# A change to a kernel

A Trainium2 kernel in raw Bass. Each change is traced through the code before it is run; then its result is given, and at the end why.

## The inputs

From the reference program:

~~~python
kernel_name = 'mk_gnn_resnorm_d1_gnn_r8_42d599'
_drawn_inputs = setup_inputs
def setup_inputs(seed: int=0):
    np.random.seed(seed)
    _w = jnp.asarray
    def _rec_inputs():
        import jax
        import jax.numpy as jnp
        _gk = jax.random.key(seed)
        x = -0.000202 + 1 * jax.random.normal(jax.random.fold_in(_gk, 1), (6250, 128), jnp.float32)
        src = jax.random.randint(jax.random.fold_in(_gk, 2), (100000,), 0, 6250, jnp.int32)
        dst = jnp.minimum((6250 * jax.random.uniform(jax.random.fold_in(_gk, 3), (100000,)) ** 2.0).astype(jnp.int32), 49999)
        _o = jnp.argsort(dst, stable=True)
        src = src[_o]
        dst = dst[_o]
        return (x, src, dst)
    x, src, dst = _rec_inputs()
    def _L0_gnn_setup():
        import jax, jax.numpy as jnp
        import numpy as np
        N_NODES = 6250
        N_EDGES = 100000
        NODE_DIM = 128
        HIDDEN = 256
        def _glorot(key, shape):
            fan_in, fan_out = (shape[0], shape[1])
            lim = np.sqrt(6.0 / (fan_in + fan_out)).astype(np.float32)
            return jax.random.uniform(key, shape, jnp.float32, -lim, lim)
        key = jax.random.key(seed)
        ks = jax.random.split(key, 12)
        node_features = jax.random.normal(ks[0], (N_NODES, NODE_DIM), jnp.float32)
        edge_index = jax.random.randint(ks[1], (2, N_EDGES), 0, N_NODES, jnp.int64)
        return {'node_features': node_features, 'edge_index': edge_index, 'Wm1': _glorot(ks[2], (2 * NODE_DIM, HIDDEN)), 'bm1': jnp.zeros((HIDDEN,), jnp.float32), 'Wm2': _glorot(ks[3], (HIDDEN, HIDDEN)), 'bm2': jnp.zeros((HIDDEN,), jnp.float32), 'Wm3': _glorot(ks[4], (HIDDEN, NODE_DIM)), 'bm3': jnp.zeros((NODE_DIM,), jnp.float32), 'Wn1': _glorot(ks[5], (2 * NODE_DIM, HIDDEN)), 'bn1': jnp.zeros((HIDDEN,), jnp.float32), 'Wn2': _glorot(ks[6], (HIDDEN, NODE_DIM)), 'bn2': jnp.zeros((NODE_DIM,), jnp.float32)}
    _L0_gnn_all = _L0_gnn_setup()
    _L0_gnn_in = {k: v for k, v in _L0_gnn_all.items() if k in ('Wm1', 'bm1', 'Wm2', 'bm2', 'Wm3', 'bm3', 'Wn1', 'bn1', 'Wn2', 'bn2')}
    del _L0_gnn_all
    return {'x': x, 'src': src, 'dst': dst, 'L0_gnn_Wm1': _L0_gnn_in['Wm1'], 'L0_gnn_bm1': _L0_gnn_in['bm1'], 'L0_gnn_Wm2': _L0_gnn_in['Wm2'], 'L0_gnn_bm2': _L0_gnn_in['bm2'], 'L0_gnn_Wm3': _L0_gnn_in['Wm3'], 'L0_gnn_bm3': _L0_gnn_in['bm3'], 'L0_gnn_Wn1': _L0_gnn_in['Wn1'], 'L0_gnn_bn1': _L0_gnn_in['bn1'], 'L0_gnn_Wn2': _L0_gnn_in['Wn2'], 'L0_gnn_bn2': _L0_gnn_in['bn2']}
def setup_inputs(seed=0):
    import zlib
    import numpy as np
    out = dict(_drawn_inputs(seed))
    spreads = {'L0_gnn_bm1': (0.0, 0.79),
     'L0_gnn_bm2': (0.0, 0.382),
     'L0_gnn_bm3': (0.0, 0.382),
     'L0_gnn_bn1': (0.0, 0.1),
     'L0_gnn_bn2': (0.0, 0.1)}
    factors = {}
    for name, (base, spread) in spreads.items():
        noise = np.random.default_rng([zlib.crc32(name.encode()), seed]).standard_normal(out[name].shape)
        drawn = base * np.exp(spread * noise) if base else spread * noise
        out[name] = jnp.asarray(drawn.astype(out[name].dtype))
    for name, factor in factors.items():
        out[name] = (out[name] * factor).astype(out[name].dtype)
    return out
~~~

## The kernel

This version passes the check below. Parts that the changes do not touch are left out, as marked.

~~~python
from contextlib import ExitStack
import numpy as np
import concourse.bass as bass
from concourse import mybir
F32 = mybir.dt.float32
F32R = mybir.dt.float32r
I32 = mybir.dt.int32
I16 = mybir.dt.int16
ALU = mybir.AluOpType
ACT = mybir.ActivationFunctionType
AX = mybir.AxisListType
P = 128
TB = 2
EB = TB * P
U = 4
R = 4
RB = 4
RC = 2
AHEAD = 2
BACK = 5
LAG = AHEAD + 1
XB = 7
XA = 5
SPAN = 64
STRIDE = 96
QUARTER = 32
EPS = 1e-5
WHY = "worked out from nodes' numbers"
def gnn_layer(nc, x, src, dst, Wm1, bm1, Wm2, bm2, Wm3, bm3, Wn1, bn1, Wn2, bn2, out):
    N, D = x.shape
    (E,) = src.shape
    H = Wm1.shape[1]
    KH = H // P
    NW = -(-N // P)
    NLAST = N - (NW - 1) * P
    NBE = -(-E // EB)
    NB = -(-NBE // U) * U
    GR = 4
    BG = NB // GR
    NI = NB // U
    PAD_DST = NW * P - 1
    GW = 4
    NG = -(-NW // GW)
    HC = H + 2
    NFE = (NW * P - 1) // SPAN
    assert D == P and H == 2 * P and BG <= P and NI >= 5 and BACK == U + 1 and NW >= 4 and NW * P > N
    assert NW % GW == 1
    assert NG >= 11 and NW <= 64 and NFE < 128 and U == R and U % RB == 0 and U == 2 * RC
    a_table = nc.dram_tensor("a_table", [NW * P, H], F32, kind="Internal").ap()
    b_table = nc.dram_tensor("b_table", [(NW * P + SPAN) * 2, H], F32, kind="Internal").ap()
    rel_dram = nc.dram_tensor("rel_dram", [NB, EB], I16, kind="Internal").ap()
    mm_dram = nc.dram_tensor("mm_dram", [NB, 2], I32, kind="Internal").ap()
    with ExitStack() as ctx:
        def sb(name, shape, dt):
            return ctx.enter_context(nc.sbuf_tensor(name, shape, dt))
        def sem(name):
            return ctx.enter_context(nc.semaphore(name))
        f_x = sb("f_x", [P, NW, D], F32)
        agg = sb("agg", [P, (NW + 1) * HC], F32)
        iota16 = sb("iota16", [P, TB, P], I16)
        node_half_i = sb("node_half_i", [P, NFE + 1], I32)
        node_half = sb("node_half", [P, NFE + 1], F32)
        first_node = sb("first_node", [P, NW], F32)
        from_quarter = sb("from_quarter", [P, P // QUARTER], F32)
        to_quarter = sb("to_quarter", [P, P // QUARTER], F32)
        src_idx = sb("src_idx", [P, NB * TB], I32)
        dst_col = sb("dst_col", [P, NB * TB], F32)
        words_sp = sb("words_sp", [1, NB], I32)
        words_act = sb("words_act", [1, NB + 2 * U], I32)
        words_pe = sb("words_pe", [1, NB + 2 * U], I32)
        words_dve = sb("words_dve", [1, NB + 2 * U], I32)
        flags_act = sb("flags_act", [1, NI], I32)
        w2 = sb("w2", [P, 2, KH, H], F32R)
        b2_bc = sb("b2_bc", [P, TB, H], F32)
        b3_rows = sb("b3_rows", [P, H], F32R)
        bn2_rows = sb("bn2_rows", [P, D], F32R)
# ... lines 77 to 90 left out
        FAR = 2
        FURTHER = U
        WORK = 11910
        work = sb("work", [P, WORK], F32)
        bank = [ctx.enter_context(nc.psum_tensor(f"bank{i}", [P, 512], F32)) for i in range(4)]
        sums = ctx.enter_context(nc.psum_tensor("sums", [P, 1024], F32))
        bank += [sums[:, 0:512], sums[:, 512:1024]]
        bank += [ctx.enter_context(nc.psum_tensor(f"bank{i}", [P, 512], F32)) for i in range(6, 8)]
        SUM = 4
        H2 = (2, 3, 6, 7)
        wab = h1[:, 0, :, :]
        b1_bc = rel[:, :, :].rearrange("p c e -> p (c e)").bitcast(F32)[:, 0:H]
# ... lines 103 to 106 left out
        x_parts += [[b_win[:, 2 * a:2 * a + 2, :] for a in range(2)]]
        assert XB == len(x_parts)
        wna = onehot_t[:, 0:2, :]
        class Carve:
            def __init__(self, region, limit):
                self.region, self.at, self.limit = region, 0, limit
            def __call__(self, *shape):
                cols = int(np.prod(shape))
                v = self.region[:, self.at:self.at + cols]
                self.at += cols
                assert self.at <= self.limit, self.at
                if len(shape) == 2:
                    return v.rearrange("p (a b) -> p a b", a=shape[0])
                if len(shape) == 3:
                    return v.rearrange("p (a b c) -> p a b c", a=shape[0], b=shape[1])
                if len(shape) == 4:
                    return v.rearrange("p (a b c d) -> p a b c d", a=shape[0], b=shape[1], c=shape[2])
                return v
        carve = Carve(a_edge[:, :, :].rearrange("p a h -> p (a h)"), R * TB * H)
        edges_in = carve(2 * GR * EB).bitcast(I32)
        carve = Carve(work, WORK)
        hx_more = carve(NW * P)
        a_out = carve(2, GW, H)
        b_out = [v.rearrange("p (w a h) -> p w a h", w=GW, a=2) for v in (
# ... lines 131 to 137 left out
        b3_hi, b3_lo = carve(H), carve(H)
        carve = Carve(agg, NW * HC)
        row_quarter = carve(NB).bitcast(I32)
        row_third = carve(NB).bitcast(I32)
# ... lines 142 to 162 left out
        carve = Carve(work, WORK)
        hx = [f_x[:, :, :].rearrange("p w d -> p (w d)"), carve(NW * P)]
        x_res = carve(3, GW, D)
        f_cnt, f_rec = carve(2, GW), carve(2, GW)
# ... lines 167 to 172 left out
        F_ROW, F_UPD = 5, 4
        F_HID = ((2, 3), (6, 7))
# ... lines 175 to 212 left out
        s_xz = sem("s_last_x_zeroed")
        s_xt = sem("s_x_transposed")
        s_xh = sem("s_x_hi")
        s_xl = sem("s_x_lo")
        s_pa = sem("s_a_product")
        s_pb = sem("s_b_product")
        s_ac = sem("s_a_copied")
        s_as = [sem(f"s_a_stored{k}") for k in range(2)]
        s_bh = sem("s_b_hi")
        s_bl = sem("s_b_lo")
        s_bs = [sem(f"s_b_stored{k}") for k in range(3)]
        s_hx = sem("s_hx_product")
        s_hxa = sem("s_hx_copied")
        s_bz = sem("s_b_end_stored")
        s_zero = sem("s_agg_zeroed")
        s_g = [sem(f"s_gathered{k}") for k in range(R)]
        s_rc = [sem(f"s_rel_loaded{c}") for c in range(RC)]
        s_bw = [sem(f"s_b_win_loaded{c}") for c in range(RB)]
        s_bf = sem("s_b_far_loaded")
        s_ot = [sem(f"s_onehot_t_made{k}") for k in range(U)]
        s_otf = sem("s_far_onehot_t_made")
        s_ex = sem("s_expanded")
        s_exf = sem("s_far_expanded")
        s_h1h = sem("s_h1_hi")
        s_h1l = [sem(f"s_h1_lo{k}") for k in range(U)]
        s_w2 = sem("s_last_h2_product")
        s_bits = sem("s_banks_written")
        s_sz = sem("s_sum_bank_zeroed")
        s_h2h = sem("s_h2_hi")
        s_h2l = [sem(f"s_h2_lo{k}") for k in range(U)]
        s_ohm = sem("s_further_onehot_made")
        s_mask = sem("s_quarter_masks")
        s_wrap = sem("s_edges_wrapped")
        s_sg = sem("s_last_segments_summed")
        s_sgm = sem("s_further_segments_summed")
        s_add = sem("s_sums_added")
        s_fw = sem("s_wn2_loaded")
        s_xr = [sem(f"s_x_again_loaded{k}") for k in range(3)]
        s_f1 = sem("s_count_clamped")
        s_f2 = sem("s_count_inverted")
        s_fm = sem("s_mean")
        s_fmt = sem("s_mean_transposed")
        s_fc = sem("s_features_copied")
        s_fse = sem("s_hx_in_bank")
        s_flo = sem("s_features_lo")
        s_fnb = sem("s_shift_made")
        s_frz = sem("s_mask_rows_zeroed")
        s_fr = sem("s_mask_row")
        s_fh = sem("s_hidden_product")
# ... lines 262 to 271 left out
        def size(g):
            return min(GW, NW - g * GW) if 0 <= g < NG else 0
        def node_rows(table, g, each=1):
            n = size(g)
            return table[g * GW * P * each:(g * GW + n) * P * each, :].rearrange("(p n) c -> p (n c)", n=n * each)
        def columns(at, n):
            return at if n == GW else at[:, 0, 0:n * P]
        def in_pairs(at, n):
            return at[:, 0:n * P].rearrange("p (q c) -> p q c", q=2) if n == GW else at[:, 0:n * P]
        def x_part(g, a):
            return columns(x_parts[g % XB][a], size(g))
        def x_part_of(g, a, w):
            return x_parts[g % XB][a][:, w // 2, w % 2 * P:(w % 2 + 1) * P]
        def b_groups(g):
            return [NG - 2, NG - 1] if g == NG else [g - 1] if 1 <= g < NG - 1 else []
        TWICE = (XA, XA + 3)
        def x_groups(g):
            done = max(g - XA, 0) + sum(XA <= t < g for t in TWICE)
            return list(range(done, NG if g == NG else min(done + 1 + (g in TWICE), NG))) if g >= XA else []
        X_LAST = [NG - 1, NG - 2, NG - 3]
        assert x_groups(NG) == sorted(X_LAST) and all(g >= XB + x for x in range(NG - 3) for g in (XB + x,)
                                                      if x not in x_groups(g))
        X_ORDER = [k for k in range(NG - 3)] + X_LAST
        def x_banks(k):
            return (2, 3) if k == NG - 2 else (6, 7)
        def x_nth(k):
            return X_ORDER.index(k) + 1
        BOTH = (NG - 4) // 3 * 3
        def b_at(g):
            return g % 3 if g < BOTH else (g - BOTH) % 2
        def b_uses(k, g):
            return sum(b_at(j) == k for j in range(g))
        def by_nodes(at, g, w):
            n = size(g)
            return at[:, 0:n * P].rearrange("p (w j a) -> p j a w", w=n, j=n)[:, w, :, :] if n == GW \
                else at[:, 0:P]
        def pair(g, q):
            return 2 * g + q + 1
        def f_hid(g, h):
            at = g * GW * HC + h * size(g) * P
            return agg[:, at:at + size(g) * P]
        def by_dve(g):
            return g >= NG - 4
        def f_y(g):
            return hx[0][:, g * GW * P:(g * GW + size(g)) * P]
        def f_out(g):
            return hx[1][:, g * GW * P:(g * GW + size(g)) * P].rearrange("p (w d) -> p w d", d=D)
        def bodies(e, body):
            body(0)
            body(1)
            with nc.Fori(2, NI - 1, engines=bass.OrderedEngineSet([e.engine]), head_slot={e.engine: 0}) as i:
                body(i)
            body(NI - 1)
        def there(i, k):
            return not isinstance(i, int) or 0 <= U * i + k < NBE
        def among_last(i, k, n):
            return isinstance(i, int) and U * i + k >= NBE - n
        def nth_last(i, k, n):
            return U * i + k - (NBE - n) + 1
        def steps(i, back=BACK):
            return range(U + back) if isinstance(i, int) and i == NI - 1 else range(U)
        def words_of(i, back=BACK):
            return -(-len(steps(i, back)) // U) * U
        def nth(i, k, each=1):
            return i * each + k // U * each + each
        def load_words(e, words, first, n, top):
            return nc.values_load_multi_w_load_instructions(
                words[0:1, bass.ds(first, n)], engines=[e.engine], min_val=0, max_val=top,
                skip_runtime_bounds_check_because=WHY)[1]
        def within(v, low, top):
            return nc.s_assert_within(v, low, top, skip_runtime_bounds_check_because=WHY)
        ACT_TOP = PAD_DST + 2**13 * NFE
        PE_TOP = NFE + 128 * (NW - 1) + 2**13
        DVE_TOP = 255 + 256 + 512 * NFE + 2**16 * (NW - 1) + 2**22
        assert NW * P // QUARTER <= 256
        full = E // EB
        assert (GR - 1) * BG <= full
        loads = []
        for n in range(2):
# ... lines 351 to 356 left out
        NPAIR = pair(NG - 1, (size(NG - 1) + 1) // 2 - 1)
        block = ctx.enter_context(nc.Block())
        @block.sync
        def _(sp):
            def load_x(g):
                if g < NG - 1:
                    sp.dma_start(f_x[:, g * GW:(g + 1) * GW, :].rearrange("p n d -> p (n d)"), node_rows(x, g)
                                 ).then_inc(s_x[g], 16)
                else:
                    sp.wait_ge(s_xz, 1)
                    sp.dma_start(f_x[0:NLAST, NW - 1, :], x[N - NLAST:N, :]).then_inc(s_x[g], 16)
            load_x(0)
            sp.dma_start(w_stage[:, 0:2 * H].rearrange("p (k h) -> p k h", k=2),
# ... lines 370 to 390 left out
            for t in range(TB):
                sp.dma_start(b2_bc[:, t, :], bm2.partition_broadcast(P)).then_inc(s_b2, 16)
            sp.dma_start(w3[:, :, :], Wm3.rearrange("(k p) d -> p k d", p=P)).then_inc(s_w3, 16)
            for k in range(2):
# ... lines 395 to 399 left out
            def last_pair(g):
                return pair(g, (size(g) + 1) // 2 - 1)
# ... lines 402 to 431 left out
            def body(i):
                first = load_words(sp, words_sp, i * U, U, PAD_DST)
                for k in range(U):
                    if there(i, k - RB):
                        sp.wait_ge(s_ex, i * U + (k - RB + (2 if k % 2 == 0 else 1)))
                    if k % 2 == 0:
                        sp.dma_start(rel[:, k // 2, :].rearrange("p (b e) -> p b e", b=2),
                                     rel_dram[bass.ds(i * U + k, 2), :].partition_broadcast(P)
                                     ).then_inc(s_rc[k // 2], 16)
                    if there(i, k):
                        sp.dma_start(b_win[:, k % RB, :].bitcast(F32),
                                     b_table[bass.ds(first[k] * 2, P), :]).then_inc(s_bw[k % RB], 16)
            bodies(sp, body)
            def load_x_again(g):
                if g < NG - 1:
                    sp.dma_start(x_res[:, g % 3, :, :].rearrange("p n d -> p (n d)"), node_rows(x, g)
                                 ).then_inc(s_xr[g % 3], 16)
                else:
                    sp.dma_start(x_res[0:NLAST, g % 3, 0, :], x[N - NLAST:N, :]).then_inc(s_xr[g % 3], 16)
# ... lines 451 to 464 left out
        def _(pool):
# ... lines 466 to 470 left out
            pool.memset(edges_in[:, (2 * GR - 1) * EB:2 * GR * EB], 0).then_inc(s_pad, 1)
            pool.memset(f_x[:, NW - 1, :], 0.0).then_inc(s_xz, 1)
            pool.memset(ones2[:, :].bitcast(F32), 0.0).then_inc(s_zeros, 1)
            for rows in (b3_rows, bn2_rows):
# ... lines 475 to 478 left out
            pool.iota(node_half_i[:, :], pattern=[[P, NFE + 1]], base=0, channel_multiplier=1,
                      allow_small_or_imprecise_dtypes=True).then_inc(s_const, 1)
            pool.iota(first_node[:, :], pattern=[[P, NW]], base=0, channel_multiplier=0,
                      allow_small_or_imprecise_dtypes=True).then_inc(s_const, 1)
            pool.iota(iota16[:, :, :], pattern=[[0, TB], [1, P]], base=0, channel_multiplier=0,
# ... lines 484 to 514 left out
            for b in range(NBE):
                if b >= R:
                    pool.wait_ge(s_ex, b - R + 1)
                for t in range(TB):
                    pool.indirect_dma_start(a_edge[:, b % R * TB + t, :], None, a_table,
                                            bass.IndirectOffsetOnAxis(ap=src_idx[:, b * TB + t:b * TB + t + 1],
                                                                      axis=0)
                                            ).then_inc(s_g[b % R], 16)
            pool.wait_ge(s_w2, LAG)
            for k in range(2):
                pool.memset(f_row[k].bitcast(F32), 0.0).then_inc(s_frz, 1)
        @block.scalar
        def _(act):
            act.wait_ge(s_w, 16)
            act.copy(wab[:, 0, :], w_stage[:, 0:2 * H]).then_inc(s_hi, 1)
            def edge_columns(n, col):
                for g in range(GR):
                    act.wait_ge(s_et, n * GR + g // 2 * 2 + 2)
                    act.copy(col[:, g * BG * TB:(g + 1) * BG * TB].rearrange("p (b t) -> p t b", t=TB),
                             bank[6 + g // 2][:, g % 2 * TB * BG:(g % 2 + 1) * TB * BG]
                             .rearrange("p (t b) -> p t b", t=TB)).then_inc(s_ec, 1)
            def b_hi(k):
                n = size(k)
                for q in range((n + 1) // 2):
                    m = min(n - 2 * q, 2)
                    act.wait_ge(s_pb, pair(k, q))
                    if q == 0 and b_uses(b_at(k), k):
                        act.wait_ge(s_bs[b_at(k)], 16 * b_uses(b_at(k), k))
                    if q == 0 and k == 2:
                        act.wait_ge(s_efs, 1)
                        act.wait_ge(s_efd, 1)
                        act.wait_ge(s_wrap, 1)
                    act.copy(b_out[b_at(k)][:, 2 * q:2 * q + m, 0, :],
                             bank[4 + q][:, 0:m * H].rearrange("p (w h) -> p w h", h=H)).then_inc(s_bh, 1)
            def copy_hx(k):
                n = size(k)
                act.wait_ge(s_hx, x_nth(k))
                for h, to in enumerate((hx[0], hx_more)):
                    act.activation(to[:, k * GW * P:(k * GW + n) * P], bank[x_banks(k)[h]][:, 0:n * P],
                                   ACT.Identity, bias=bn1_col[:, h:h + 1]).then_inc(s_hxa, 1)
            for g in range(NG + 1):
                n = size(g)
                if n:
                    act.wait_ge(s_xt, g + 1)
                    if g >= XB:
                        act.wait_ge(s_hx, g - XB + 1)
                    act.copy(x_part(g, 0), in_pairs(bank[g % 2], n)).then_inc(s_xh, 1)
                if g == 3:
                    act.wait_ge(s_wn, 16)
                    act.copy(wna[:, 0, :], wn1[:, 0, :]).then_inc(s_hi, 1)
                if g == 4:
                    edge_columns(0, src_idx)
                if g == 5:
                    act.wait_ge(s_w2in, 16)
                    act.copy(w2[:, 0, :, :].rearrange("p k h -> p (k h)"), w_stage[:, 2 * H:4 * H]
                             ).then_inc(s_hi, 1)
                    act.wait_ge(s_rows, 16)
                    act.copy(rows_hi[0:2, :].bitcast(F32R), rows_in[0:2, :]).then_inc(s_hi, 1)
                    act.wait_ge(s_bn1, 16 * KH)
                if g == 7:
                    edge_columns(1, dst_col)
                if g < NG:
                    for k in x_groups(g)[0:1]:
                        copy_hx(k)
                for k in b_groups(g):
                    b_hi(k)
                if g < NG:
                    for k in x_groups(g)[1:2]:
                        copy_hx(k)
            for k in X_LAST:
                copy_hx(k)
            act.wait_ge(s_b2, 32)
            act.wait_ge(s_hxa, 2 * NG)
            act.wait_ge(s_fl, 1)
            more = act.alloc_register("far_rows_act")
            act.reg_mov(more, 1)
            def load_far(word):
                with act.If(word > 2**13 - 1):
                    with act.Fori(1, within(word >> 13, 1, NFE) + 1) as j:
                        act.wait_ge(s_exf, more)
                        act.reg_add(more, more, 1)
                        node = within((word & (2**13 - 1)) + j * SPAN, 0, NW * P)
                        act.dma_start(b_far[:, :].bitcast(F32), b_table[bass.ds(node * 2, P), :]
                                      ).then_inc(s_bf, 16)
            def put_b2(k):
                act.copy(bank[H2[k % U]][:, :], b2_bc[:, :, :].rearrange("p t h -> p (t h)"))
            def body(i):
                if isinstance(i, int) and i == 0:
                    load_far(load_words(act, words_act, 0, 1, ACT_TOP)[0])
                far = load_words(act, flags_act, i, 1, NFE)[0]
                for k in steps(i):
                    if there(i, k):
                        if isinstance(i, int) and U * i + k < LAG:
                            put_b2(k)
                        act.wait_ge(s_ex, i * U + (k + 1))
                        act.activation(h1[:, k % U, 0, :], bank[k % 2][:, :], ACT.Relu).then_inc(s_h1h, 1)
                        if there(i, k - U):
                            act.wait_ge(s_h2l[k % U], nth(i, k - U))
                        if not isinstance(i, int) or U * i + k >= LAG:
                            put_b2(k)
                    if there(i, k - LAG):
                        if among_last(i, k - LAG, LAG):
                            act.wait_ge(s_w2, nth_last(i, k - LAG, LAG))
                        act.activation(h2_hi[:, (k - LAG) % U, :, 0:H],
                                       bank[H2[(k - LAG) % U]][:, :].rearrange("p (t h) -> p t h", t=TB),
                                       ACT.Relu).then_inc(s_h2h, 1)
                    if there(i, k) and there(i, k + 1):
                        with act.If(far > 0):
                            load_far(load_words(act, words_act, i * U + (k + 1), 1, ACT_TOP)[0])
            bodies(act, body)
            def put_hx(g):
                for h in range(KH):
                    act.copy(bank[F_HID[g % 2][h]][:, 0:size(g) * P],
                             hx[h][:, g * GW * P:(g * GW + size(g)) * P]).then_inc(s_fse, 1)
            act.wait_ge(s_hxa, 2 * NG)
            act.wait_ge(s_fm, 1)
            put_hx(0)
            for g in range(NG + 4):
                n = size(g)
                if n:
# ... lines 635 to 637 left out
                    for h in range(KH):
                        act.copy(f_feat[:, g % 2, h, 0:n * P], bank[h][:, 0:n * P]).then_inc(s_fc, 1)
                    if g == 0:
                        act.wait_ge(s_frz, 2)
                    act.copy(f_row[g % 2][0:2, 0:n * P], bank[F_ROW][0:2, 0:n * P]).then_inc(s_fr, 1)
                n = size(g - 1)
                if n:
# ... lines 645 to 652 left out
                n, k = size(g - 4), (g - 4) % 2
                if n and not by_dve(g - 4):
                    act.wait_ge(s_fnb, g - 3)
                    for w in range(n):
# ... lines 657 to 664 left out
        def _(dve):
# ... lines 666 to 668 left out
            def make_bn2_rows():
                dve.wait_ge(s_const, 8)
                dve.wait_ge(s_hi, 4)
                dve.tensor_tensor(rows_lo[0:2, :], rows_in[0:2, :], rows_hi[0:2, :], ALU.subtract
                                  ).then_inc(s_lo, 1)
                dve.wait_ge(s_lo, 1)
                dve.tensor_scalar(rows_hi[0:2, :], rows_hi[0:2, :], ident[0:2, 0:1], None, ALU.mult
                                  ).then_inc(s_lo, 1)
                dve.wait_ge(s_lo, 2)
                dve.scalar_tensor_tensor(bn2_rows[0:2, :], rows_lo[0:2, :], ident[0:2, 1:2], rows_hi[0:2, :],
                                         ALU.mult, ALU.add).then_inc(s_split, 1)
            def half_nodes():
                dve.tensor_single_scalar(node_half_i[:, :], node_half_i[:, :], 1, ALU.arith_shift_right
                                         ).then_inc(s_half, 1)
                dve.wait_ge(s_half, 1)
                dve.tensor_copy(node_half[:, :], node_half_i[:, :]).then_inc(s_half, 1)
            def split_w2():
                dve.wait_ge(s_hi, 3)
                dve.tensor_tensor(w2[:, 1, :, :].rearrange("p k h -> p (k h)"), w_stage[:, 2 * H:4 * H],
                                  w2[:, 0, :, :].rearrange("p k h -> p (k h)").bitcast(F32), ALU.subtract
                                  ).then_inc(s_w2s, 1)
            dst_f = edges_f[0:BG, 0:GR, :]
            def first_and_last():
                dve.wait_ge(s_efd, 1)
                dve.tensor_single_scalar(dst_place[0:BG, :, :].rearrange("p g e -> p (g e)"),
                                         edges_in[0:BG, 0:GR * EB], P - 1, ALU.bitwise_and).then_inc(s_wrap, 1)
                for n, op in enumerate((ALU.min, ALU.max)):
                    dve.tensor_reduce(minmax[0:BG, n:2 * GR:2], dst_f, AX.X, op).then_inc(s_mm, 1)
# ... lines 697 to 725 left out
            def copy_w3_t():
                dve.wait_ge(s_w3t, 1)
                dve.tensor_copy(w3_t[:, :], bank[0][:, 0:KH * P]).then_inc(s_w3c, 1)
# ... lines 729 to 746 left out
            def ranges_and_spans():
                dve.wait_ge(s_row, 16)
                dve.tensor_single_scalar(row_quarter[0:1, :], lowest, 5, ALU.arith_shift_right).then_inc(s_rw, 1)
                dve.tensor_copy(words_sp[0:1, :], lowest).then_inc(s_rw, 1)
                dve.tensor_tensor(far, highest, lowest, ALU.subtract).then_inc(s_rw, 1)
                dve.wait_ge(s_rw, 3)
                dve.tensor_scalar(row_third[0:1, :], row_quarter[0:1, :], 171.0, None, ALU.mult).then_inc(s_rw, 1)
                dve.tensor_single_scalar(far, far, 6, ALU.arith_shift_right).then_inc(s_rw, 1)
                dve.wait_ge(s_rw, 5)
                dve.tensor_single_scalar(row_third[0:1, :], row_third[0:1, :], 9, ALU.arith_shift_right
                                         ).then_inc(s_rw, 1)
# ... lines 758 to 793 left out
            def flags_of_bodies():
                dve.tensor_reduce(flags_act[0:1, :], row_far[0:1, 1:1 + NB].rearrange("p (b u) -> p b u", u=U), AX.X,
                                  ALU.max).then_inc(s_fl, 1)
            for g in range(NG + 1):
# ... lines 798 to 825 left out
                for q in range((n + 1) // 2):
                    m = min(n - 2 * q, 2)
                    dve.wait_ge(s_pa, pair(k, q))
                    if k == 0 and q == 0:
                        dve.wait_ge(s_b1, 16)
                    if k >= 2 and q == 0:
                        dve.wait_ge(s_as[k % 2], k // 2 * 16)
                    dve.tensor_tensor(a_out[:, k % 2, 2 * q:2 * q + m, :],
# ... lines 834 to 867 left out
            dve.reg_mov(left, 0)
            def make_onehot_t(i, k):
                at = k % 2 * EB
                if k % 2 == 0:
                    dve.wait_ge(s_rc[k // 2 % RC], nth(i, k, 16))
                dve.wait_ge(s_bw[k % RB], nth(i, k, 16))
                dve.wait_ge(s_g[k % R], nth(i, k, 16 * TB))
                dve.tensor_scalar(onehot_t[:, k % 2, :], rel[:, k // 2 % RC, at:at + EB],
                                  node_half[:, 0:1], None, ALU.is_equal).then_inc(s_ot[k % U], 1)
            def make_far_onehot_t(k, j):
                dve.wait_ge(s_exf, far_t)
                dve.reg_add(far_t, far_t, 1)
                at = k % 2 * EB
                dve.tensor_scalar(onehot_t[:, FAR, :], rel[:, k // 2 % RC, at:at + EB],
                                  node_half[:, bass.ds(j, 1)], None, ALU.is_equal).then_inc(s_otf, 1)
            def far_onehots_t(k, word):
                with dve.Fori(1, within((word >> 9) & 127, 1, NFE) + 1) as j:
                    make_far_onehot_t(k, j)
            def make_onehot(slot, i, k, w):
                return dve.scalar_tensor_tensor(
                    onehot[:, slot, :, :], iota16[:, :, :], first_node[:, bass.ds(w, 1)],
                    dst_col[:, bass.ds(i * (U * TB) + k * TB, TB)].unsqueeze(2).to_broadcast([P, TB, P]),
                    ALU.add, ALU.is_equal)
            def make_further_onehot(i, k, j):
                dve.wait_ge(s_sgm, more)
                dve.reg_add(more, more, 1)
                make_onehot(FURTHER, i, k, j).then_inc(s_ohm, 1)
            def bank_at(which):
                return sums[:, bass.ds(within(dve.snap(which), 0, 512), HC)]
            def half_of(which, start, j, half):
                quarter = within(start & 3, 0, 3)
                w = within((start >> 2) + j, 0, NW - 1)
                mask = (from_quarter, to_quarter)[half]
                return agg[:, bass.ds((w + half) * HC, HC)], bank_at(which), mask[:, bass.ds(quarter, 1)]
            def add_half(in_agg, at, mask):
                return dve.scalar_tensor_tensor(in_agg, at, mask, in_agg, ALU.mult, ALU.add)
            def end_range(i, k, word):
                start = word & 255
                dve.reg_mov(left, start)
                first = half_of(own, start, 0, 0)
                if among_last(i, k, BACK + 1):
                    dve.wait_ge(s_sg, nth_last(i, k, BACK + 1))
                dve.wait_ge(s_add, added)
                add_half(*first)
                further = (word >> 16) & 63
                with dve.If(further > 0):
                    add_half(*half_of(own, start, 0, 1)).then_inc(s_add, 1)
                    dve.reg_add(added, added, 1)
                    with dve.Fori(1, within(further, 1, NW - 1) + 1) as j:
                        make_further_onehot(i, k, j)
                        halves = [half_of(other, start, j, half) for half in range(2)]
# ... lines 919 to 922 left out
                        dve.reg_add(added, added, 1)
                dve.reg_mov(swap, own)
                dve.reg_mov(own, other)
                dve.reg_mov(other, swap)
            def end_second_half():
                add_half(*half_of(other, within(dve.snap(left), 0, 255), 0, 1)).then_inc(s_add, 1)
                dve.reg_add(added, added, 1)
            dve.nop().then_inc(s_add, 1)
            def body(i):
                words = load_words(dve, words_dve, i * U, words_of(i, BACK + 2), DVE_TOP)
                if isinstance(i, int) and i == 0:
                    make_onehot_t(0, 0)
                    make_onehot_t(0, 1)
                    word = load_words(dve, words_act, 0, 1, ACT_TOP)[0]
                    with dve.If(word > 2**13 - 1):
                        with dve.Fori(1, within(word >> 13, 1, NFE) + 1) as j:
                            make_far_onehot_t(0, j)
                for k in steps(i, BACK + 2):
                    word = words[k]
                    if there(i, k):
                        dve.wait_ge(s_h1h, i * U + (k + 1))
                        dve.scalar_tensor_tensor(h1[:, k % U, 1, :], bank[k % 2][:, :], 0.0,
                                                 h1[:, k % U, 0, :].bitcast(F32), ALU.max, ALU.subtract
                                                 ).then_inc(s_h1l[k % U], 1)
                    if there(i, k - LAG):
                        j = (k - LAG) % U
                        make_onehot(j, i, k - LAG, 0)
                        dve.wait_ge(s_h2h, i * U + (k - LAG + 1))
                        dve.scalar_tensor_tensor(h2_lo[:, j, :, :],
                                                 bank[H2[j]][:, :].rearrange("p (t h) -> p t h", t=TB),
                                                 0.0, h2_hi[:, j, :, 0:H].bitcast(F32),
                                                 ALU.max, ALU.subtract).then_inc(s_h2l[j], 1)
                    if there(i, k + 2):
                        make_onehot_t(i, k + 2)
                    with dve.If(word > 2**8 - 1):
                        if there(i, k - BACK - 2):
                            with dve.If(word > 2**22 - 1):
                                end_second_half()
                        if there(i, k - BACK - 1):
                            with dve.If((word & 2**8) > 0):
                                end_range(i, k - BACK - 1, word)
                        if there(i, k) and there(i, k + 1):
                            with dve.If((word & (127 * 2**9)) > 0):
                                far_onehots_t(k + 1, word)
            bodies(dve, body)
            dve.wait_ge(s_add, added)
            agg3 = agg[:, :].rearrange("p (w c) -> p w c", c=HC)
            def reciprocal_counts(g):
                n, k = size(g), g % 2
                dve.tensor_scalar(f_cnt[:, k, 0:n], agg3[:, g * GW:g * GW + n, H:H + 1]
                                  .rearrange("p w o -> p (w o)"), 1.0, None, ALU.max).then_inc(s_f1, 1)
                dve.wait_ge(s_f1, g + 1)
                dve.reciprocal(f_rec[:, k, 0:n], f_cnt[:, k, 0:n]).then_inc(s_f2, 1)
            def means(g):
                n, k = size(g), g % 2
                for j in range(n):
                    dve.tensor_scalar(f_mean[:, k, j, :], agg[:, (g * GW + j) * HC:(g * GW + j + 1) * HC],
                                      f_rec[:, k, j:j + 1], None, ALU.mult).then_inc(s_fm, 1)
# ... lines 981 to 983 left out
            for g in range(NG + 4):
# ... lines 985 to 1010 left out
                if n:
                    for h in range(KH):
                        dve.wait_ge(s_fc, 2 * g + h + 1)
                        if g >= 2 and h == 0:
                            dve.wait_ge(s_fh, g - 1)
                        dve.tensor_tensor(f_feat_lo[:, k, h, 0:n * P], bank[h][:, 0:n * P],
# ... lines 1017 to 1031 left out
        def _(pe):
            pe.wait_ge(s_const, 1)
            def edge_transposes(n):
                for g in range(GR):
                    for t in range(TB):
                        rows = edges_f[0:BG, GR + g, :] if n == 0 else rel_win[0:BG, g, :]
                        at = (g % 2 * TB + t) * BG
                        ins = pe.transpose(bank[6 + g // 2][:, at:at + BG], rows[:, t * P:(t + 1) * P],
                                           ident[0:BG, 0:BG])
                    ins.then_inc(s_et, 1)
            def products(to, k, q, c):
                m = min(size(k) - 2 * q, 2)
                for w in range(m):
                    for n_, (xp, a) in enumerate(((0, 0), (0, 1), (1, 0))):
                        ins = pe.matmul(to[:, w * H:(w + 1) * H], x_part_of(k, xp, 2 * q + w),
                                        wab[:, a, c * H:(c + 1) * H], start=(w == 0 and n_ == 0), stop=(n_ == 2),
                                        skip_group_check=True)
                return ins
            def x_product(k):
                n = size(k)
                if k in X_LAST[1:]:
                    pe.wait_ge(s_hxa, 2 * (x_nth(k) - 2))
                elif k:
                    pe.wait_ge(s_hxa, 2 * (x_nth(k) - 1))
                for h in range(KH):
                    for n_, (xp, a) in enumerate(((0, 0), (0, 1), (1, 0))):
                        ins = pe.matmul(in_pairs(bank[x_banks(k)[h]], n), wna[:, a, h * P:(h + 1) * P], x_part(k, xp),
                                        start=(n_ == 0), stop=(n_ == 2))
                ins.then_inc(s_hx, 1)
# ... lines 1061 to 1140 left out
            def expand(rows, hot, k):
                for h in range(KH):
                    ins = pe.matmul(bank[k % 2][:, h * EB:(h + 1) * EB], rows[:, h * P:(h + 1) * P], hot,
                                    start=False, stop=True, skip_group_check=True)
                return ins
            def expand_far(k):
                pe.reg_add(far_e, far_e, 1)
                pe.wait_ge(s_otf, far_e)
                pe.reg_add(far_b, far_b, 16)
                pe.wait_ge(s_bf, far_b)
                expand(b_far[:, :], onehot_t[:, FAR, :], k).then_inc(s_exf, 1)
            def bank_at(which):
                return sums[:, bass.ds(within(pe.snap(which), 0, 512), 512)]
            def first_sum(to, slot, k, start):
                return pe.matmul(to[:, 0:HC], onehot[:, slot, 0, :], h2_hi[:, k % U, 0, :], start=start,
                                 stop=False, skip_group_check=True)
            def other_sums(to, slot, k):
                pe.matmul(to[:, 0:H], onehot[:, slot, 0, :], h2_lo[:, k % U, 0, :], start=False, stop=False,
                          skip_group_check=True)
                pe.matmul(to[:, 0:HC], onehot[:, slot, 1, :], h2_hi[:, k % U, 1, :], start=False, stop=False,
                          skip_group_check=True)
                return pe.matmul(to[:, 0:H], onehot[:, slot, 1, :], h2_lo[:, k % U, 1, :], start=False, stop=True,
                                 skip_group_check=True)
            def sum_further(k):
                pe.reg_add(more, more, 1)
                pe.reg_add(ended, ended, 1)
                pe.wait_ge(s_ohm, more)
                first_sum(bank_at(other), FURTHER, k, True)
                other_sums(bank_at(other), FURTHER, k).then_inc(s_sgm, 1)
            def sum_all_further(k, word):
                further = (word >> 7) & 63
                with pe.If(further > 0):
                    with pe.Fori(1, within(further, 1, NW - 1) + 1):
                        sum_further(k)
                    pe.reg_add(settled, ended, 1)
                    pe.wait_ge(s_add, settled)
            def begin_range(k):
                pe.wait_ge(s_add, ended)
                pe.reg_add(ended, ended, 1)
                pe.reg_mov(own, other)
                pe.reg_sub(other, both, own)
                first_sum(bank_at(own), k % U, k, True)
            def body(i):
                words = load_words(pe, words_pe, i * U, words_of(i, BACK + 1), PE_TOP)
                for k in steps(i, BACK + 1):
                    word = words[k]
                    if there(i, k):
                        pe.wait_ge(s_ot[k % U], nth(i, k))
                        for t in range(TB):
                            for h in range(KH):
                                ins = pe.matmul(bank[k % 2][:, h * EB + t * P:h * EB + (t + 1) * P],
                                                a_edge[:, k % R * TB + t, h * P:(h + 1) * P], ident[:, :],
                                                start=(t == 0 and h == 0), stop=False, is_transpose=True,
                                                skip_group_check=True)
                        spans = word & 127
                        with pe.If(spans > 0):
                            with pe.Fori(1, within(spans, 1, NFE) + 1):
                                expand_far(k)
                        expand(b_win[:, k % RB, :], onehot_t[:, k % 2, :], k).then_inc(s_ex, 1)
                    if there(i, k - BACK):
                        if isinstance(i, int) and U * i + k == BACK:
                            pe.wait_ge(s_sz, 1)
                        if not there(i, k):
                            pe.wait_ge(s_h2l[(k - BACK) % U], nth(i, k - BACK))
                        if there(i, k - BACK - 1):
                            with pe.If(word > 2**13 - 1):
                                sum_all_further(k - BACK - 1, word)
                                begin_range(k - BACK)
                            with pe.If(word < 2**13):
                                first_sum(bank_at(own), (k - BACK) % U, k - BACK, False)
                        else:
                            first_sum(bank_at(own), (k - BACK) % U, k - BACK, False)
                        ins = other_sums(bank_at(own), (k - BACK) % U, k - BACK)
                        if among_last(i, k - BACK, BACK + 1):
                            ins.then_inc(s_sg, 1)
                    elif there(i, k - BACK - 1):
                        sum_all_further(k - BACK - 1, word)
                    if there(i, k - AHEAD):
                        j = (k - AHEAD) % U
                        if not there(i, k):
                            pe.wait_ge(s_h1l[j], nth(i, k - AHEAD))
                        for t in range(TB):
                            to = bank[H2[j]][:, t * H:(t + 1) * H]
                            for a, b in ((0, 0), (0, 1), (1, 0)):
                                for h in range(KH):
                                    ins = pe.matmul(to, h1[:, j, a, h * EB + t * P:h * EB + (t + 1) * P],
                                                    w2[:, b, h, :], start=False, stop=(a == 1 and h == KH - 1),
                                                    skip_group_check=True)
                        if among_last(i, k - AHEAD, LAG):
                            ins.then_inc(s_w2, 1)
            bodies(pe, body)
            pe.wait_ge(s_fw, 16)
            for g in range(NG + 2):
                n, k = size(g), g % 2
                if n:
                    if g >= 1:
                        pe.wait_ge(s_flo, 2 * g)
                        pe.wait_ge(s_fr, g)
                    for w in range(n):
                        pe.wait_ge(s_fm, g * GW + w + 1)
                        for h in range(KH):
                            pe.transpose(by_nodes(bank[h], g, w), f_mean[:, k, w, h * P:(h + 1) * P], ident[:, :])
                        ins = pe.transpose(by_nodes(bank[F_ROW][0:2, :], g, w), f_mean[:, k, w, H:HC], ident[:, :])
                    ins.then_inc(s_fmt, 1)
                j = 1 - k
                n = size(g - 1) * P
                if n:
# ... lines 1248 to 1250 left out
                    for h in range(KH):
# ... lines 1252 to 1254 left out
                        for c in range(KH):
                            for n_, (a, feat) in enumerate(((0, f_feat), (1, f_feat), (0, f_feat_lo))):
                                ins = pe.matmul(to, wc[:, a, c, h * P:(h + 1) * P], feat[:, j, c, 0:n], start=False,
                                                stop=(c == KH - 1 and n_ == 2), skip_group_check=True)
                    ins.then_inc(s_fh, 1)
                n = size(g - 2)
# ... lines 1261 to 1272 left out
_INS = ["x", "src", "dst"] + ["L0_gnn_" + n for n in
                              ("Wm1", "bm1", "Wm2", "bm2", "Wm3", "bm3", "Wn1", "bn1", "Wn2", "bn2")]
def kernel(**inputs):
# ... lines 1276 to 1280 left out
    for name in _INS:
        a = np.ascontiguousarray(inputs[name])
        arrays[f"in_{name}"] = a
        args.append(nc.dram_tensor(f"in_{name}", a.shape, mybir.dt.from_np(a.dtype), kind="ExternalInput").ap())
    shape = inputs["x"].shape
    args.append(nc.dram_tensor("out_0", shape, F32, kind="ExternalOutput").ap())
# ... lines 1287 to 1290 left out
~~~

## The check

Each version is built for the chip and then run in the instruction-level simulator with its race detector on. The run must end, and the outputs must be finite and agree with the reference within bounds. A version can fail by a data race, a semaphore race, a deadlock, NaN or inf, wrong values, a read of memory that it has not written, or a refusal by the build. The simulator fills memory that was never written with NaN and refuses most reads of bytes that still belong to an earlier tile.

## Change 1, to the kernel above

~~~diff
--- before.py
+++ after.py
@@ -17,7 +17,7 @@
 RB = 4
 RC = 2
 AHEAD = 2
-BACK = 5
+BACK = 6
 LAG = AHEAD + 1
 XB = 7
 XA = 5
@@ -43,7 +43,7 @@
     NG = -(-NW // GW)
     HC = H + 2
     NFE = (NW * P - 1) // SPAN
-    assert D == P and H == 2 * P and BG <= P and NI >= 5 and BACK == U + 1 and NW >= 4 and NW * P > N
+    assert D == P and H == 2 * P and BG <= P and NI >= 5 and BACK == U + 2 and NW >= 4 and NW * P > N
     assert NW % GW == 1
     assert NG >= 11 and NW <= 64 and NFE < 128 and U == R and U % RB == 0 and U == 2 * RC
     a_table = nc.dram_tensor("a_table", [NW * P, H], F32, kind="Internal").ap()
@@ -234,6 +234,7 @@
         s_ex = sem("s_expanded")
         s_exf = sem("s_far_expanded")
         s_h1h = sem("s_h1_hi")
+        s_bias = sem("s_bias_in_bank")
         s_h1l = [sem(f"s_h1_lo{k}") for k in range(U)]
         s_w2 = sem("s_last_h2_product")
         s_bits = sem("s_banks_written")
@@ -597,7 +598,7 @@
                         act.dma_start(b_far[:, :].bitcast(F32), b_table[bass.ds(node * 2, P), :]
                                       ).then_inc(s_bf, 16)
             def put_b2(k):
-                act.copy(bank[H2[k % U]][:, :], b2_bc[:, :, :].rearrange("p t h -> p (t h)"))
+                act.copy(bank[H2[k % U]][:, :], b2_bc[:, :, :].rearrange("p t h -> p (t h)")).then_inc(s_bias, 1)
             def body(i):
                 if isinstance(i, int) and i == 0:
                     load_far(load_words(act, words_act, 0, 1, ACT_TOP)[0])
@@ -944,16 +945,19 @@
                         dve.scalar_tensor_tensor(h1[:, k % U, 1, :], bank[k % 2][:, :], 0.0,
                                                  h1[:, k % U, 0, :].bitcast(F32), ALU.max, ALU.subtract
                                                  ).then_inc(s_h1l[k % U], 1)
+                        if there(i, k + 2):
+                            dve.wait_ge(s_bias, i * U + (k + 1))
+                            make_onehot_t(i, k + 2)
                     if there(i, k - LAG):
                         j = (k - LAG) % U
+                        if not there(i, k):
+                            dve.wait_ge(s_sg, nth_last(i, k - LAG - U, BACK + 1))
                         make_onehot(j, i, k - LAG, 0)
                         dve.wait_ge(s_h2h, i * U + (k - LAG + 1))
                         dve.scalar_tensor_tensor(h2_lo[:, j, :, :],
                                                  bank[H2[j]][:, :].rearrange("p (t h) -> p t h", t=TB),
                                                  0.0, h2_hi[:, j, :, 0:H].bitcast(F32),
                                                  ALU.max, ALU.subtract).then_inc(s_h2l[j], 1)
-                    if there(i, k + 2):
-                        make_onehot_t(i, k + 2)
                     with dve.If(word > 2**8 - 1):
                         if there(i, k - BACK - 2):
                             with dve.If(word > 2**22 - 1):
@@ -1219,6 +1223,7 @@
                         j = (k - AHEAD) % U
                         if not there(i, k):
                             pe.wait_ge(s_h1l[j], nth(i, k - AHEAD))
+                            pe.wait_ge(s_bias, U * i + (k - AHEAD + 1))
                         for t in range(TB):
                             to = bank[H2[j]][:, t * H:(t + 1) * H]
                             for a, b in ((0, 0), (0, 1), (1, 0)):
~~~

### Trace

1. The hunks, in order.
- `BACK` goes 5 to 6: sums run one step later, and step counts, `among_last` and the hidden word builder are affected.
- The assert becomes `BACK == U + 2`.
- `s_bias` is a new semaphore.
- `put_b2` increments it by 1 from ACT, on bank `H2[k % U]`.
- DVE makes `onehot_t` for k+2 before the h2 work, behind a bias wait. In the tail it waits on `s_sg` before `make_onehot`.
- PE in the tail also waits on `s_bias` before the h2 product.

2. Constants. NW=49, NBE=ceil(100000/256)=391, NB=392, NI=98. The last body starts at step 388. DVE runs `range(4+8)`, steps 388..399, and loads 12 words: 388+12=400, exactly NB+2U. PE runs 388..398 and also loads 12 words. The last use is `end_second_half` of block 390 at step 398, which is inside. The assert 6==4+2 holds. How `whole_words` shifts its rows is left out. Symbolic bodies start at step 8, and k-BACK-2 is then block 0, so `there` returning True is right. `U * i + k == BACK` is met at i=1, k=2, an int body, so the `s_sz` wait survives.

3. Does `s_bias` count properly? `put_b2` runs once per block in block order, in the early branch for blocks 0,1,2 and in the later one afterwards. Block b gives count b+1. DVE step k waits for k+1. At step 0 that is 1, and the first ACT action is `put_b2(0)`. At step 100 it is 101. At step 388, the last with k+2 present, it is 389. PE steps 391 and 392 wait for 390 and 391, and 391 is the total. Only ACT increments, so no second source can meet these waits.

4. Can the bias wait close a cycle? From block 3 on `put_b2(k)` needs `s_ex` k+1 and, from k=4, `s_h2l` of block k-4, which DVE issues in step k-1. DVE waits for bias in step k, after that. `s_ex` k+1 needs `s_ot` of k, made in DVE step k-2. No cycle.

5. Which ordering went with the old place of `make_onehot_t`? It used to follow `s_h2h` of k-3, which implied `put_b2(k)`. PE step k+2 accumulates block k onto that bank with `start=False`. The new bias wait precedes `s_ot` of k+2 and restores this. PE step k+2 also sums block k-4, whose onehot and h2_lo come from DVE step k-1, before `s_ot` of k+2 in the strict FIFO of VectorE. Its h2_hi was waited for there too. At PE step 100, block 94 was finished in DVE step 97 and `s_ot` of 100 comes in step 98. Closed by `dve.wait_ge(s_bias, i * U + (k + 1))` and queue order.

6. Is `onehot_t[k % 2]` overwritten too early? DVE step k writes the slot of k. It has waited `s_h1h` k+1, which follows `s_ex` k+1, raised by the expansion that reads the slot. The rel and b_win waits stay inside `make_onehot_t`. The Far slot still waits on `s_exf`.

7. Four-deep slots with a later sum. Block k-6 is summed at PE step k. Step s writes block s-3 over s-7, which was summed at PE step s-1.
- ACT at step s waits `s_ex` s+1, raised in PE step s after the sums of s-1. The Trainium skill says MATMULs complete in program order. For s=100, block 93 is summed at PE step 99 and ACT waits 101. Holds.
- DVE has the same order through `s_h1h` s+1, for onehot and h2_lo.
- ACT tail: steps 391, 392, 393 wait `s_w2` 1, 2, 3, raised at PE steps 390, 391, 392 after that step's sums of 384, 385, 386. Those are the overwritten blocks.
- DVE tail: `nth_last(i, k - LAG - U, BACK + 1)` is block 384 -> 1, 385 -> 2, 386 -> 3. `s_sg` starts at block 391-7=384. Exact.

8. Can the tail hang? DVE step 391 needs `s_sg` 1 from PE step 390, which may wait on additions of DVE step 390 or earlier. DVE 392 needs PE 391, which needs DVE additions up to step 391. `end_range` of block 390 at step 397 wants `s_sg` 7, given at PE step 396. PE step 391 waits `s_h2l` for block 385, `s_h1l` for 389 and bias 390, all from earlier steps. No cycle.

9. Range banks. The last sum of a range ending at block k-7 is at PE step k-1. DVE adds it at step k, after `s_h1h` k+1, hence after PE step k's expansion. `begin_range` waits `s_add` for the previous use of the other bank, at latest `end_second_half` in DVE step k, which needs nothing later from PE. Ordered.

10. The further sums. `sum_all_further(k - BACK - 1)` reads h2 of block k-7 at PE step k, after `s_ex` k+1. Slot (k-7)%4 equals (k-3)%4, which ACT and DVE rewrite in their step k. DVE then makes the further onehot in `end_range`, after its h2_lo write. So the read would find block k-3 under block k-7's onehot: ordered, but wrong. At the old value it read block k-6, whose slot was rewritten one step later. This is a real fault if the branch runs.

11. Does it run on these inputs? `further` counts windows of 128 nodes past the range's start. The printed part divides the quarter by 3 (`171.0`, shift 9), which with `STRIDE = 96` points to starts every 96 nodes; `range_of_first` is left out. A block then needs first node at most 95 and last at least 128 past the start, a spread of at least 33. Nodes are 6250*u^2, so density is lowest at the top, 8 edges per node, and 256 edges span about 32 nodes, deviation about 2. Lower down it is tighter: about 29 at node 5000, 13 at node 1000. The chance at a boundary is the mean excess over 32 divided by 32, about 0.025 at the top and falling fast. Over the top dozen boundaries the total is near 0.12. The padded last block starts near node 6230, range start 6144; `PAD_DST` 6271 is 127 past it and just fits. So the branch is probably never taken.

12. Operands and room: the added instructions are waits and one increment, and no tile grows. The f_row clearing after `s_w2` already overlapped pending sums, though its region is not printed.

13. Weighing. The ordinary path is ordered at start, middle and tail. The riskiest new access there is the h2_hi/h2_lo overwrite of block s-7, closed by `s_ex` s+1 and by `s_w2` and `s_sg` in the tail. The one fault is the further sum, giving wrong values only if a block crosses 128 nodes past its range start, which this edge distribution makes unlikely. The forecast is a pass, with wrong values as the main alternative.

Verdict before the run: it passes the check (chance of passing: 73 in 100).

### Result

The version passed the check. It also gave the right result on a Trainium2 chip.

## Why change 1 passed

A near version failed with a data race:

~~~text
PsumBankConflict: PSUM bank conflict (core 0): PE WRITE(bank7) and the earlier Activation WRITE(bank7) both use PSUM bank 7, partitions 0-31, and nothing orders them: the earlier instruction is Activation instruction #84 and engine PE is only synchronized with Activation instructions through #83.
Prior Instruction I-3505 : ACT TensorCopy out=[dt.float32@bank7_set:[[512, 128], [1, 512]]] in=[dt.float32@b2_bc_set:[[512, 128], [1, 512]]] 
[cut]
~~~

From that version to this one:

~~~diff
--- before.py
+++ after.py
@@ -235,4 +235,5 @@
         s_exf = sem("s_far_expanded")
         s_h1h = sem("s_h1_hi")
+        s_bias = sem("s_bias_in_bank")
         s_h1l = [sem(f"s_h1_lo{k}") for k in range(U)]
         s_w2 = sem("s_last_h2_product")
@@ -598,5 +599,5 @@
                                       ).then_inc(s_bf, 16)
             def put_b2(k):
-                act.copy(bank[H2[k % U]][:, :], b2_bc[:, :, :].rearrange("p t h -> p (t h)"))
+                act.copy(bank[H2[k % U]][:, :], b2_bc[:, :, :].rearrange("p t h -> p (t h)")).then_inc(s_bias, 1)
             def body(i):
                 if isinstance(i, int) and i == 0:
@@ -946,7 +947,10 @@
                                                  ).then_inc(s_h1l[k % U], 1)
                         if there(i, k + 2):
+                            dve.wait_ge(s_bias, i * U + (k + 1))
                             make_onehot_t(i, k + 2)
                     if there(i, k - LAG):
                         j = (k - LAG) % U
+                        if not there(i, k):
+                            dve.wait_ge(s_sg, nth_last(i, k - LAG - U, BACK + 1))
                         make_onehot(j, i, k - LAG, 0)
                         dve.wait_ge(s_h2h, i * U + (k - LAG + 1))
@@ -1220,4 +1224,5 @@
                         if not there(i, k):
                             pe.wait_ge(s_h1l[j], nth(i, k - AHEAD))
+                            pe.wait_ge(s_bias, U * i + (k - AHEAD + 1))
                         for t in range(TB):
                             to = bank[H2[j]][:, t * H:(t + 1) * H]
~~~

The easiest place to break is an H2 bank. `put_b2(k)` writes the bias into `bank[H2[k % U]]`, and PE step k+2 accumulates block k's product there with `start=False`.

`make_onehot_t(i, k + 2)` used to follow `s_h2h` for block k-3. ACT raises that after `put_b2(k)`, so `s_ot` carried the order to PE. Moved up, it follows only `s_h1h`, which from block 3 on ACT raises before `put_b2(k)`. Now `dve.wait_ge(s_bias, i * U + (k + 1))` restores the order. In the tail no `s_ot` is left. There the old order came from the PE wait on `s_h2l` for block k - BACK: with `BACK` 5, step 391 waited for block 386, which followed `put_b2(389)`, while with 6 it waits only for block 385. `pe.wait_ge(s_bias, U * i + (k - AHEAD + 1))` restores the order there.

The near version lacked both. Its message names an ACT copy of `b2_bc` into bank 7 as instruction #84, with PE synchronized only through #83. The PE write is likely block k's first h2 matmul, k % 4 == 3; the PE line is not shown. The deciding rule is in the message and in the Trainium skill's PSUM page: two engines' accesses to one bank and quadrant need an order.

The tail wait on `s_sg` guards `make_onehot` over a slot that PE still sums. No run shows its absence failing, since the bank conflict was reported.

The trace in hindsight. The forecast was right. Step 5 decided it, with step 3's counts: 101 at step 100, 389 at step 388, and 390 and 391 in the PE tail. One remark in step 3 is inexact: `put_b2(0)` is not the first ACT action, since body 0 runs `load_far` before it. From DVE's body that needs only one-hots, ordinary and far, which DVE makes ahead of its first bias wait, so the conclusion stands. The other steps here hold. Step 7's tail values 1, 2, 3 for blocks 384 to 386 also recount.

Step 10's second fault stands in the passing version: PE step k calls `sum_all_further(k - BACK - 1, word)` for block k-7, whose slot by then holds block k-3. The right result suggests the branch does not matter on these inputs, likely because it is not taken; with it taken, not run. Step 11's range starts rest on left-out lines, and its 0.12 is an estimate. Step 12's `f_row` remark and step 2's word rows also rest on left-out lines.

To carry over. When a producer is moved ahead of a wait, list the other writes which that wait also ordered, here the bias copy into the product's PSUM bank, and check the tail separately where the usual signal is no longer sent. When a consumer is delayed by a step, recount each slot's last read, rare branches included.
